# A change to a kernel

A Trainium2 kernel in raw Bass. Each change is traced through the code before it is run; then its result is given, and at the end why.

## The inputs

The reference program's inputs, by name, type and shape:

~~~text
x: float32 [1, 128, 256]
ctx_1024: float32 [1, 12544, 256]
mask_BxS2_ff1: float32 [1, 12544]
mask_BxSxS2_bk0: bool [1, 128, 12544]
L0_xattn_gamma_x: float32 [256]
L0_xattn_beta_x: float32 [256]
L0_xattn_gamma_l: float32 [256]
L0_xattn_beta_l: float32 [256]
L0_xattn_Wq: float32 [256, 512]
L0_xattn_Wkv: float32 [256, 1024]
L0_xattn_Wo: float32 [512, 256]
L0_attn_W_in: float32 [1024, 256]
L0_attn_conv_w: float32 [512, 1, 4]
L0_attn_conv_b: float32 [512]
L0_attn_A_log: float32 [512, 16]
L0_attn_D: float32 [512]
L0_attn_W_out: float32 [256, 512]
L0_ffn_shared_w1: float32 [256, 1024]
L0_ffn_shared_b1: float32 [1024]
L0_ffn_shared_w2: float32 [1024, 256]
L0_ffn_shared_b2: float32 [256]
L0_ffn_router_w: float32 [256, 8]
L0_ffn_router_b: float32 [8]
L0_ffn_exp_w1: float32 [8, 256, 1024]
L0_ffn_exp_b1: float32 [8, 1024]
L0_ffn_exp_w2: float32 [8, 1024, 256]
L0_ffn_exp_b2: float32 [8, 256]
L1_xattn_wq: float32 [256, 256]
L1_xattn_bq: float32 [256]
L1_xattn_wk: float32 [256, 256]
L1_xattn_bk: float32 [256]
L1_xattn_wv: float32 [256, 256]
L1_xattn_bv: float32 [256]
L1_attn_time_mix_k: float32 [1, 1, 256]
L1_attn_time_mix_v: float32 [1, 1, 256]
L1_attn_time_mix_r: float32 [1, 1, 256]
L1_attn_time_mix_g: float32 [1, 1, 256]
L1_attn_time_decay: float32 [16]
L1_attn_time_faaaa: float32 [16]
L1_attn_W_r: float32 [256, 256]
L1_attn_W_k: float32 [256, 256]
L1_attn_W_v: float32 [256, 256]
L1_attn_W_g: float32 [256, 256]
L1_attn_W_o: float32 [256, 256]
L1_attn_ln_w: float32 [256]
L1_attn_ln_b: float32 [256]
L1_ffn_W1: float32 [8, 256, 1024]
L1_ffn_b1: float32 [8, 1024]
L1_ffn_W2: float32 [8, 1024, 256]
L1_ffn_b2: float32 [8, 256]
L1_ffn_Wr: float32 [256, 8]
L1_ffn_br: float32 [8]
L2_xattn_ln_g: float32 [256]
L2_xattn_ln_b: float32 [256]
L2_xattn_w_in: float32 [1024, 256]
L2_xattn_wp_w1: float32 [128, 256]
L2_xattn_wp_b1: float32 [128]
L2_xattn_wp_ln_g: float32 [128]
L2_xattn_wp_ln_b: float32 [128]
L2_xattn_wp_w2: float32 [3, 128]
L2_xattn_wp_b2: float32 [3]
L2_xattn_w_out: float32 [256, 1024]
L2_xattn_b_out: float32 [256]
L2_attn_W_in: float32 [256, 1024]
L2_attn_W_conv: float32 [512, 1, 4]
L2_attn_b_conv: float32 [512]
L2_attn_W_xproj: float32 [512, 48]
L2_attn_W_dt: float32 [16, 512]
L2_attn_b_dt: float32 [512]
L2_attn_A_log: float32 [512, 16]
L2_attn_D: float32 [512]
L2_attn_W_out: float32 [512, 256]
L2_ffn_w1: float32 [256, 128]
L2_ffn_b1: float32 [128]
L2_ffn_w2: float32 [128, 8]
L2_ffn_b2: float32 [8]
L2_ffn_expert_W: float32 [8, 256, 256]
L2_ffn_expert_b: float32 [8, 256]
L3_attn_Wq: float32 [256, 256]
L3_attn_bq: float32 [256]
L3_attn_Wk: float32 [256, 256]
L3_attn_bk: float32 [256]
L3_attn_Wv: float32 [256, 256]
L3_attn_bv: float32 [256]
L3_ffn_W1: float32 [8, 256, 1024]
L3_ffn_b1: float32 [8, 1024]
L3_ffn_W2: float32 [8, 1024, 256]
L3_ffn_b2: float32 [8, 256]
~~~

## The kernel

This version passes the check below. Parts that the changes do not touch are left out, as marked.

~~~python
from contextlib import ExitStack
import numpy as np
import concourse.bass as bass
from concourse import mybir
P = 128
DIM = 256
DC = DIM // P
BANK = 512
EPS = 1e-5
ALU = mybir.AluOpType
ACT = mybir.ActivationFunctionType
AX = mybir.AxisListType
# ... lines 13 to 16 left out
TILES = 7
# ... lines 18 to 28 left out
    def sb(self, name, shape, dt=F32):
        return self.memory.enter_context(self.nc.sbuf_tensor(f"{self.name}_{name}", shape, dt))
# ... lines 31 to 33 left out
    def sem(self, name):
        if name not in self.sems:
            self.sems[name] = self.memory.enter_context(self.nc.semaphore(f"{self.name}_{name}"))
        return self.sems[name]
# ... lines 38 to 51 left out
    S.unstarted = []
def after(eng, sem, n):
    eng.wait_ge(sem, n + 1)
class Link:
    def __init__(self, eng, sem):
        self.eng, self.sem, self.n = eng, sem, 0
# ... lines 58 to 63 left out
        self.sem, self.total = sem, 0
# ... lines 65 to 67 left out
def run_ahead(eng, steps, first, both, second, started=False):
# ... lines 69 to 75 left out
def norm_vector(dve, link, S, tag, x, xn, w, rows=P):
# ... lines 77 to 84 left out
def norm_scalar(act, S, tag, w, rows=P):
    act.wait_ge(S.sem(tag + "_var"), 1)
    act.activation(w[:rows, 9:10], w[:rows, 8:9], ACT.Sqrt).then_inc(S.sem(tag + "_std"), 1)
def turn_tensor(pe, S, tag, xn, ps, ident, ready=None):
    pe.wait_ge(S.sem(ready or tag + "_xn"), 1)
    for c in range(DC):
        last = pe.transpose(ps[:, c * P:(c + 1) * P], xn[:, c * P:(c + 1) * P], ident[:, :])
# ... lines 92 to 116 left out
    act.activation(probs, probs, ACT.Exp, accum_out=w[:, 1:2]).then_inc(S.sem(tag + "_exp"), 1)
def l3_attn(nc, A, R):
    H, HD = 16, 16
    with Stage(nc, "l3a") as S:
        w = S.sb("w", [P, DC, 3 * DIM])
        bias = S.sb("bias", [P, 3 * DIM])
        xn, xT, nw = S.sb("xn", [P, DIM]), S.sb("xT", [P, DC, P]), S.sb("nw", [P, 16])
        qkv = S.sb("qkv", [P, 3 * DIM])
        qk, s, e, top = S.sb("qk", [P, DIM]), S.sb("s", [P, H]), S.sb("e", [P, H]), S.sb("top", [P, H])
        pt, pqk, pv = S.psum("pt"), S.psum("pqk"), S.psum("pv")
        loads = Loads(S.sem("weights"))
# ... lines 128 to 141 left out
                dve.wait_ge(S.sem("weights"), loads.total)
# ... lines 143 to 166 left out
                pe.wait_ge(S.sem("weights"), loads.total)
# ... lines 168 to 181 left out
        b1 = S.sb("b1", [P, E, FC])
# ... lines 183 to 185 left out
        steps = S.sb("steps", [P, 2, LIM])
# ... lines 187 to 191 left out
        pt, pm = S.psum("pt"), S.psum("pm")
        ph = [S.psum(f"ph{b}", 2) for b in range(2)]
        py = [S.psum(f"py{b}") for b in range(2)]
# ... lines 195 to 298 left out
    steps = R.keys // CHUNK // 2
    rows = A["ctx"].rearrange("(n t p) d -> n p t d", t=TILES, p=P)
    turned = R.nT.rearrange("c p (n k) -> n p c k", k=CHUNK)
# ... lines 302 to 309 left out
        pt = [S.psum(f"pt{b}", 4) for b in range(2)]
# ... lines 311 to 389 left out
def find_maximum(nc, S, A, R, heads, kc, per_chunk, qb, source, project, w_k, bias_k, top, masks, split, chunks, seed=None):
    nc = S.nc
    steps = R.keys // MAX_CHUNK // 2
    src = source.rearrange("c p (n k) -> n p c k", k=MAX_CHUNK)
    rope = project == "rope"
    mem = ExitStack()
    with mem:
        def sb(name, shape, dt=F32):
            return mem.enter_context(nc.sbuf_tensor(f"{S.name}_max_{name}", shape, dt))
# ... lines 399 to 422 left out
        sem = lambda n: S.counted("max_" + n)
        copied = {None: (), "key": (5,), "query_key": (2, 4, 6)}[masks]
# ... lines 425 to 428 left out
        per = [len(range(u, pairs, n_ps)) for u in range(n_ps)]
# ... lines 430 to 490 left out
                    dve.memset(top[:, :], -3.0e38).then_inc(sem("top"), 1)
                else:
                    dve.tensor_copy(top[:, :], seed[:, :]).then_inc(sem("top"), 1)
# ... lines 494 to 515 left out
                def maximum(b, i, pr):
                    u, j = pair_counts(b, i, pr)
                    if pr == 0:
                        after(dve, sem("top"), i * 2 + b + 1)
                    after(dve, sem(f"scores{u}"), j + 1)
                    dve.tensor_reduce(red[b][:, 2 * pr:2 * pr + 2], psc[u][:, :, 0:MAX_CHUNK], AX.X,
                                      ALU.max).then_inc(sem(f"scores_read{u}"), 1)
# ... lines 523 to 525 left out
                    after(dve, sem("top"), i * 2 + b + 1)
                    dve.tensor_tensor(top[:, :], top[:, :], red[1 - b][:, :], ALU.max).then_inc(sem("top"), 1)
# ... lines 528 to 558 left out
                    after(dve, sem("top"), 2 * steps + 2)
# ... lines 560 to 562 left out
                        sem("top"), 1)
                if copied:
                    after(dve, sem("top"), 2 * steps + 2 + len(copied))
                    dve.tensor_tensor(top[:, :], top[:, :], red[0][:, :], ALU.max).then_inc(sem("top"), 1)
# ... lines 567 to 741 left out
    for n, at in enumerate(QUARTERS):
# ... lines 743 to 745 left out
        self.S, self.rows = S, rows
# ... lines 747 to 767 left out
        def sb(name, shape, dt=F32):
            return mem.enter_context(nc.sbuf_tensor(f"{S.name}_att_{name}", shape, dt))
        self.S, self.masks, self.wide = S, masks, heads == 8
# ... lines 771 to 773 left out
        self.kt = [sb(f"kt{b}", [P, kc, CHUNK]) if self.wide else sb(f"kt{b}", [STACK + 3, 16, CHUNK], BF16)
                   for b in range(2)]
        self.kt_count = 16 * len(QUARTERS) if self.wide else 16 * len(PARTS_OF_K)
        self.vin = [sb(f"vin{b}", [P, DC, CHUNK] if project else [P, TILES, DIM]) for b in range(2)]
# ... lines 778 to 781 left out
        sem = lambda n: self.S.counted("att_" + n)
# ... lines 783 to 790 left out
def attend(nc, S, R, heads, per_chunk, q, chunks, w_v, bias_v, top, masks, O, sums, last_tile=None, side=None):
# ... lines 792 to 794 left out
    steps = R.keys // CHUNK // 2
    octets = heads // 8
    mem = ExitStack()
    project = w_v is not None
    kt, vin, kt_count = chunks.kt, chunks.vin, chunks.kt_count
    with mem:
        def sb(name, shape, dt=F32):
            return mem.enter_context(nc.sbuf_tensor(f"{S.name}_att_{name}", shape, dt))
# ... lines 803 to 806 left out
        pt = [sb(f"pt{b}", [P, 8, P]) for b in range(2)]
# ... lines 808 to 819 left out
        sem = lambda n: S.counted("att_" + n)
# ... lines 821 to 836 left out
        with nc.Block() as block:
# ... lines 838 to 937 left out
            def _(act):
                def exps(i, t, o):
# ... lines 940 to 946 left out
                    if masks == "key":
                        act.sem_inc(S.sem("exps_begun"), 1)
                        tile_ap = R.mask_col[:, bass.ds(i * per_body + t, 1)]
                        ins = act.activation(pt[u][:, :, :], psc[u][:, :, :].rearrange("p a (b q) -> p (a b) q", q=P),
                                             ACT.Exp, bias=tile_ap)
                    else:
                        ins = act.activation(pt[u][:, :, :], psc[u][:, :, :].rearrange("p a (b q) -> p (a b) q", q=P),
# ... lines 954 to 970 left out
            def _(pe):
# ... lines 972 to 977 left out
                def values(i, t):
                    b, s = t // TILES, t % TILES
                    vb, j = tile_counts(i, t)
                    after(pe, sem(f"vin{b}"), (i + 1) * 16)
                    after(pe, sem(f"v{vb}"), j)
                    for d in range(DC):
                        last = pe.matmul(pv[vb][:, 0:heads * vd], vin[b][:, d, s * P:(s + 1) * P], w_v[:, d, :],
                                         start=(d == 0), stop=(d == DC - 1))
                    last.then_inc(sem(f"v_proj{vb}"), 1)
                def scores(i, t, o, keys=None):
# ... lines 988 to 1015 left out
                def weigh(i, t, o, vals=None):
                    u, j = octet_counts(i, t, o)
                    vb, jv = tile_counts(i, t)
                    after(pe, sem(f"probs{u}"), j + 1)
                    if vals is None:
                        after(pe, sem(f"v{vb}"), jv + 1)
                    vv = v[vb] if vals is None else vals
                    for k in range(8):
                        h = 8 * o + k
                        if wide:
                            out = O[64 * (h % 2):64 * (h % 2) + vd, (h // 2) * P:(h // 2 + 1) * P]
                            lhs = vv[:, h, :]
                        else:
                            out = O[32 * (h % 4):32 * (h % 4) + vd + 1, (h // 4) * P:(h // 4 + 1) * P]
                            lhs = vv[:, h, :]
                        last = pe.matmul(out, lhs, pt[u][:, h // 2 + 4 * (h % 2) if wide else k, :], start=False, stop=False, skip_group_check=True)
                    done, n = weighed(i, t, o)
                    last.then_inc(done, 1)
                    if o == octets - 1 and t % TILES == TILES - 1 and vals is None:
                        after(pe, done, n + 1)
                        pe.sem_inc(sem(f"chunk_used{t // TILES}"), 1)
# ... lines 1037 to 1054 left out
                def body(i, last_body):
                    for n, (t, o) in enumerate(order):
                        if n + 1 < len(order):
                            start(i, *order[n + 1], last_body)
                        elif not last_body:
                            start(i + 1, *order[0], False)
                        weigh(i, t, o)
                        if t % TILES < 4:
                            side.project(pe, 2 * i + t // TILES, t % TILES)
# ... lines 1064 to 1066 left out
                if steps > 1:
                    with pe.Fori(0, steps - 1) as i:
                        body(i, False)
                body(steps - 1, True)
                if last_tile:
                    scores(steps, 0, 0, keys=last_tile[0])
                    weigh(steps, 0, 0, vals=last_tile[1])
# ... lines 1074 to 1084 stand in the diff
            return mem.enter_context(nc.sbuf_tensor(f"{S.name}_side_{name}", shape, dt))
        self.S, self.proj = S, proj
        self.xin, self.rest = sb("xin", [P, DC, CHUNK]), sb("rest", [P, DC, CHUNK])
        self.kp = sb("kp", [P, 3, DC, CHUNK], BF16)
        self.kf = self.xin
        if proj:
            self.w, self.bias = proj
            self.kf = sb("kf", [P, DC, CHUNK])
            self.px = mem.enter_context(nc.psum_tensor(f"{S.name}_side_px", [P, BANK], F32))
        self.src = A["ctxT"].rearrange("(c p) (n k) -> n p c k", p=P, k=CHUNK)
        self.dst = R.KS.rearrange("c p (n k) -> n p c k", k=CHUNK)
    def sem(self, n):
        return self.S.counted("side_" + n)
    def load(self, sp, m):
# ... lines 1099 to 1103 left out
        sp.dma_start(self.xin[:, :, :], self.src[bass.ds(m, 1)].squeeze(0)).then_inc(self.sem("xin"), 16)
    def spill(self, sp, m):
        after(sp, self.sem("low"), 2 * (m + 1) if self.proj else m + 1)
# ... lines 1107 to 1118 left out
    def evacuate(self, act, m, n):
# ... lines 1120 to 1123 left out
        act.activation(self.kf[:, c, side * SPLIT:(side + 1) * SPLIT], self.px[:, 0:SPLIT], ACT.Identity,
                       bias=self.bias[:, c:c + 1]).then_inc(self.sem("read"), 1)
# ... lines 1126 to 1158 left out
class Heads16:
    def __init__(self, nc, S, A, R, mem, masks, q_rows, proj):
        def sb(name, shape, dt=F32):
            return mem.enter_context(nc.sbuf_tensor(f"{S.name}_{name}", shape, dt))
        self.nc, self.S, self.A, self.R, self.keyed, self.proj = nc, S, A, R, masks == "key", proj
        self.q_rows = q_rows
        self.high = [sb(f"high{b}", [P, DC, CHUNK], BF16) for b in range(2)]
        self.vin = [sb(f"vin{b}", [P, DC, CHUNK] if self.keyed else [P, TILES, DIM]) for b in range(2)]
        self.kt = [sb(f"kt{b}", [STACK + 3, 16, CHUNK], BF16) for b in range(2)]
# ... lines 1168 to 1178 left out
    def sem(self, n):
        return self.S.counted("fl_" + n)
    def load_high(self, sp, i, b):
        src, sem = self.high_src[bass.ds(i * 2 + b, 1)].squeeze(0), self.sem(f"high{b}")
# ... lines 1183 to 1185 left out
    def load_values(self, sp, i, b):
        sp.dma_start(self.vin[b][:, :, :], self.v_src[bass.ds(i * 2 + b, 1)].squeeze(0)).then_inc(
            self.sem(f"vin{b}"), 16)
    def load_mask(self, sp, i, b):
        src = self.mask_src[bass.ds(i * 2 + b, 1)].squeeze(0)
        if self.keyed:
            sp.dma_start(self.mrow[b][:, :], src.broadcast_to([P, CHUNK])).then_inc(self.sem(f"mrow{b}"), 16)
        else:
            sp.dma_start(self.mq[b][:, :], src).then_inc(self.sem(f"mq{b}"), 16)
    def load_stack(self, sp, i, b):
        parts_to_rows(sp, self.kt[b], self.stack_src[bass.ds(i * 2 + b, 1)].squeeze(0), PARTS_OF_K,
                      self.sem(f"kt{b}"))
# ... lines 1198 to 1205 left out
    def ones_rows(self, act):
        for b in range(2):
            act.activation(self.kt[b][STACK:STACK + 3, :, :], self.R.ident[STACK:STACK + 3, 0:1].unsqueeze(
                2).broadcast_to([3, 16, CHUNK]), ACT.Copy, scale=0.0, bias=1.0)
    def run(self, q, qb, qb_turned, O):
        nc, S, R, keyed, sem, q_rows = self.nc, self.S, self.R, self.keyed, self.sem, self.q_rows
# ... lines 1212 to 1247 stand in the diff
                    def top_to_rows(i, b):
                        m = 2 * i + b
                        after(sp, sem("split"), m + 1)
                        if not isinstance(m, int) or m:
# ... lines 1252 to 1261 left out
                    def body(i, b):
                        m = 2 * i + b
                        i1, b1 = ahead(i, b, 1)
                        i2, b2 = ahead(i, b, 2)
                        if exists(i, b, 2):
                            after(sp, sem("max_read"), units * (m + 1))
                            sp.sem_inc(S.sem("high_begun"), 1)
                            self.load_high(sp, i2, b2)
# ... lines 1270 to 1281 stand in the diff
                    bodies(sp, body)
                @block.vector
                def _(dve):
                    dve.memset(zl[:, :], 0.0).then_inc(S.sem("constants"), 1)
                    dve.memset(zr[:, :], 0.0).then_inc(S.sem("constants"), 1)
                    for b in range(2):
                        dve.memset(v[b][:, :, :, 16:17], 1.0).then_inc(S.sem("constants"), 1)
                        dve.memset(top[b][:, :], -3.0e38).then_inc(S.sem("constants"), 1)
                    dve.memset(F[:, :], 1.0).then_inc(S.sem("constants"), 1)
# ... lines 1291 to 1295 left out
                    def mask_tiles(i, b):
                        after(dve, sem(f"mrow{b}"), i + 1)
                        dve.tensor_copy(self.mtile[b][:, :], mrow[b][:, :]).then_inc(sem(f"mtile{b}"), 1)
                    def maximum(i, b, x):
                        m = 2 * i + b
                        if x == 0:
                            after(dve, sem(f"mrow{b}"), (i + 1) * 16 if keyed else i + 1)
                            after(dve, sem("max_read"), units * m)
                            if not isinstance(m, int) or m > 1:
                                after(dve, sem("gap"), m - 1)
                        after(dve, sem(f"maxima{x % 2}"), units // 2 * m + x // 2 + 1)
                        dve.sem_inc(S.sem("max_begun"), 1)
                        dve.tensor_tensor_reduce(junk[x % 2][:, :, :], pm[x % 2][:, :, 0:SPLIT],
# ... lines 1309 to 1418 stand in the diff
                            after(pe, sem(f"high{b}"), (i + 1) * 48)
                        if not isinstance(m, int) or units * m + x > 1:
                            after(pe, sem("max_read"), units * m + x - 1)
                        c, g = x // 8, x % 8 // 2
                        for side, stationary in enumerate((qb, qb_turned)):
                            at = (32 * g + 64 * side) % P
                            last = pe.matmul(pm[x % 2][:, side, 0:SPLIT], stationary[c][at:at + 32, x % 8, :],
# ... lines 1426 to 1520 stand in the diff
                    if not keyed:
                        def copy_values(i, b):
                            after(pool, sem(f"vin{b}"), (i + 1) * 16)
                            pool.sem_inc(S.sem("copy_begun"), 1)
                            pool.tensor_copy(v[b][:, :, :, 0:16], vin[b][:, :, :].rearrange(
                                "p t (h d) -> p t h d", h=H)).then_inc(sem(f"v{b}"), 1)
# ... lines 1527 to 1533 stand in the diff
    with ExitStack() as mem:
        o_sb = mem.enter_context(nc.sbuf_tensor(f"{S.name}_o", [P, 4, P], F32))
        rec = mem.enter_context(nc.sbuf_tensor(f"{S.name}_rec", [P, 16], F32))
        out = mem.enter_context(nc.sbuf_tensor(f"{S.name}_out", [P, 16, 16], F32))
        ps = mem.enter_context(nc.psum_tensor(f"{S.name}_ops", [P, BANK], F32))
        with nc.Block() as block:
            @block.tensor
            def _(pe):
                pe.wait_ge(S.sem("o_copied"), 1)
                for s in range(4):
                    last = pe.transpose(ps[:, s * P:(s + 1) * P], o_sb[:, s, :], R.ident[:, :])
                last.then_inc(S.sem("o_turned"), 1)
            @block.vector
            def _(dve):
# ... lines 1548 to 1553 stand in the diff
                link(dve.tensor_tensor(out[:, :, :], rows[:, :, 0:16],
                                       rec[:, :].unsqueeze(2).broadcast_to([P, 16, 16]), ALU.mult))
                link(dve.tensor_tensor(R.x[:, :], R.x[:, :], out[:, :, :].rearrange("p h d -> p (h d)"), ALU.add))
def l3_xattn(nc, A, R):
    H = 16
    with Stage(nc, "l3x") as S:
# ... lines 1560 to 1563 left out
        R.ident16 = S.sb("ident16", [P, P], BF16)
        qT = S.sb("qT", [P, DC * P])
        q_rows = [S.sb(f"q_rows{b}", [STACK + 3, 16, P], BF16) for b in range(2)]
        O = S.psum("O")
        with ExitStack() as keep:
            heads = Heads16(nc, S, A, R, keep, "query_key", q_rows, None)
            with ExitStack() as mem:
                q = QueryRows(nc, S, mem, q_rows)
                pt = mem.enter_context(nc.psum_tensor("l3x_pt", [P, BANK], F32))
# ... lines 1573 to 1610 left out
def l1_xattn(nc, A, R):
    H = 16
    n_tiles = R.keys // P
    with Stage(nc, "l1x") as S:
# ... lines 1615 to 1619 left out
        bq, bv = S.sb("bq", [P, DC]), S.sb("bv", [P, DIM])
        qT = S.sb("qT", [P, DC * P])
        R.mask_col = S.sb("mask_col", [P, n_tiles])
        R.mask_bias = nc.dram_tensor("l1x_mask_bias", (1, R.keys), F32, kind="Internal").ap()
# ... lines 1624 to 1630 stand in the diff
            pt, pq, pm = [mem.enter_context(nc.psum_tensor(f"l1x_p{n}", [P, BANK], F32)) for n in range(3)]
            loads = Loads(S.sem("loads"))
            with nc.Block() as block:
                @block.sync
                def _(sp):
                    loads(sp.dma_start(mask[:, :], A["mask_row"]))
                    loads(sp.dma_start(hm[:, :], A["c_head16"]))
                    for n, name in enumerate(("wq", "wv")):
# ... lines 1639 to 1670 left out
                def _(pe):
# ... lines 1672 to 1677 left out
                    for o in range(DC):
                        for c in range(DC):
                            last = pe.matmul(pq[:, o * P:(o + 1) * P], w[:, 0, c, o * P:(o + 1) * P], xT[:, c, :],
# ... lines 1681 to 1687 stand in the diff
    with Stage(nc, "l0x") as S:
        q = S.sb("q", [P, KC, P])
        qb = [S.sb(f"qb{c}", [P, 2, P], BF16) for c in range(KC)]
        hm = S.sb("hm", [P, 2])
        top = S.sb("top", [P, H])
        wk, wv = S.sb("wk", [P, DC, INNER]), S.sb("wv", [P, DC, INNER])
        bias_k, bias_v = S.sb("bias_k", [P, KC]), S.sb("bias_v", [P, INNER])
        R.nbias_k = S.sb("nbias_k", [P, KC])
# ... lines 1696 to 1699 left out
        with ExitStack() as mem:
            def sb(name, shape, dt=F32):
                return mem.enter_context(nc.sbuf_tensor(f"l0x_{name}", shape, dt))
# ... lines 1703 to 1708 left out
            pq, pk, pv, pbk, pbv, ps0, ps1, pt = [
                mem.enter_context(nc.psum_tensor(f"l0x_p{n}", [P, BANK], F32)) for n in range(8)]
# ... lines 1711 to 1796 left out
        with ExitStack() as mem:
            chunks = KeyChunks(nc, S, A, R, mem, H, KC, R.KT, R.nT, True, None)
            find_maximum(nc, S, A, R, H, KC, 2, qb, R.nT, "rope", wk, bias_k, top, None, False, chunks, seed=ltop)
            O = S.psum("O")
# ... lines 1801 to 1803 left out
            def sb(name, shape, dt=F32):
                return mem.enter_context(nc.sbuf_tensor(f"l0x_{name}", shape, dt))
# ... lines 1806 to 1850 left out
def l2_xattn(nc, A, R):
    H, HD = 8, 128
# ... lines 1853 to 1855 left out
    steps = R.keys // CHUNK // 2
    with Stage(nc, "l2x") as S:
        w = S.sb("w", [P, DC, W])
        bias = S.sb("bias", [P, W])
# ... lines 1860 to 1864 left out
            def sb(name, shape, dt=F32):
                return mem.enter_context(nc.sbuf_tensor(f"l2x_{name}", shape, dt))
# ... lines 1867 to 1929 left out
            def sb(name, shape, dt=F32):
                return mem.enter_context(nc.sbuf_tensor(f"l2x_{name}", shape, dt))
# ... lines 1932 to 2097 left out
            def sb(name, shape, dt=F32):
                return mem.enter_context(nc.sbuf_tensor(f"l2x_{name}", shape, dt))
            b1, lg, lb = sb("b1", [H, HD]), sb("lg", [H, HD]), sb("lb", [H, HD])
# ... lines 2101 to 2246 left out
        last = dve.tensor_scalar(xc[:, c, :], pad[:, c, 0:P], taps[:, c, 0:1], None, ALU.mult)
# ... lines 2248 to 2254 left out
        last = dve.tensor_scalar(xc[:, c, :], xc[:, c, :], bias[:, c:c + 1], None, ALU.add)
# ... lines 2256 to 2291 left out
        pt, pi, pg, po = S.psum("pt"), S.psum("pi"), S.psum("pg"), S.psum("po")
        pd, py = S.psum("pd"), S.psum("py")
# ... lines 2294 to 2451 left out
    H, HD = 16, 16
# ... lines 2453 to 2470 left out
        pt, prk, pvg, po = S.psum("pt"), S.psum("prk"), S.psum("pvg"), S.psum("po")
# ... lines 2472 to 2601 left out
        b1, b1r = S.sb("b1", [P, E + 1, FC]), S.sb("b1r", [(E + 1) * FC, P])
# ... lines 2603 to 2610 left out
        pt, pm = S.psum("pt"), S.psum("pm")
        ph = [S.psum(f"ph{b}", 2) for b in range(2)]
        py = [S.psum(f"py{b}") for b in range(2)]
# ... lines 2614 to 2740 left out
        b1, b1r, b2 = S.sb("b1", [P, E, FC]), S.sb("b1r", [E * FC, P]), S.sb("b2", [E, DIM])
# ... lines 2742 to 2748 left out
        pt, pb = S.psum("pt"), S.psum("pb", 2)
        ph = [S.psum(f"ph{b}", 2) for b in range(2)]
        py = S.psum("py")
# ... lines 2752 to 2855 left out
        w1, b1, w2, b2 = S.sb("w1", [P, DC, HID]), S.sb("b1", [P, 1]), S.sb("w2", [P, E]), S.sb("b2", [P, E])
        we, be = S.sb("we", [P, E, DC, DIM]), S.sb("be", [E, DIM])
# ... lines 2858 to 2862 left out
        pt, ph, pl, po, py = [S.psum(n) for n in ("pt", "ph", "pl", "po", "py")]
# ... lines 2864 to 2937 left out
    count = np.broadcast_to(np.arange(32, dtype=f), (P, 32))
# ... lines 2939 to 2971 left out
    R = Residents()
    keys = A["ctx"].shape[0]
    R.keys = keys
    with ExitStack() as memory:
        def sb(name, shape, dt=F32):
            return memory.enter_context(nc.sbuf_tensor(name, shape, dt))
        R.x = sb("tokens", [P, DIM])
        R.ident = sb("ident", [P, P])
        R.count = sb("count", [P, 32])
        R.count8 = sb("count8", [P, 8])
        R.idx_down = sb("idx_down", [P, 8])
        R.nT = nc.dram_tensor("scratch_nT", (DC, P, keys), F32, kind="Internal").ap()
        R.KT = nc.dram_tensor("scratch_KT", (4, P, keys), F32, kind="Internal").ap()
# ... lines 2985 to 3030 left out
~~~

## The check

Each version is built for the chip and then run in the instruction-level simulator with its race detector on. The run must end, and the outputs must be finite and agree with the reference within bounds. A version can fail by a data race, a semaphore race, a deadlock, NaN or inf, wrong values, a read of memory that it has not written, or a refusal by the build. The simulator fills memory that was never written with NaN and refuses most reads of bytes that still belong to an earlier tile. The race detector takes semaphore waits and drains, with what follows from them, as order. Queue order serves between TensorE's matmuls and transposes, except in the row-tile case below; on another engine it does not order a compute instruction's write after an earlier compute instruction's read, whatever the distance. It also counts as data races, when nothing orders them, two engines on one PSUM bank and 32-partition quadrant, reads included; two matmuls from different row tiles of one tiling mode into one bank and quadrant; and two Pool instructions in which different Q7 cores both read or both write the same 16 partitions, the cores being counted from each operand's start partition. A wait on an engine's compute instruction covers its earlier compute instructions. Most reads of SBUF or PSUM bytes last written under another tensor's name are refused, padding included.

## Change 1, to the kernel above

~~~diff
--- before.py
+++ after.py
@@ -1074,11 +1074,11 @@
             @block.gpsimd
             def _(pool):
                 start_counts(pool, S)
-SLOTS = 4 * TILES
 SPLIT = CHUNK // 2
-HALF_UNITS = 8
-UNIT_SLOTS = tuple(n * SLOTS // 2 // HALF_UNITS for n in range(HALF_UNITS))
-GAP_SLOT, TURN_SLOT, FACTOR_SLOT = SLOTS // 2, 15, 19
+PAIRS = 2 * TILES
+AHEAD_UNITS = 10
+LATE_STEPS, EARLY_STEPS = (0, 0, 2, 2, 3, 3), (5, 5, 7, 7, 9, 9, 10, 10, 12, 12)
+GAP_STEP, TOP_PAIR, SPLIT_STEP, FACTOR_PAIR = 4, 6, 7, 9
 class SplitKeys:
     def __init__(self, nc, S, A, R, mem, proj):
         def sb(name, shape, dt=F32):
@@ -1212,36 +1212,62 @@
         H = 16
         C = R.keys // CHUNK
         steps = C // 2
-        per = SLOTS // 2
-        units = 2 * HALF_UNITS
+        units = 16
         high, vin, kt, mrow = self.high, self.vin, self.kt, self.mrow
         mem = ExitStack()
         def ahead(i, b, n):
             return i + (b + n) // 2, (b + n) % 2
         def exists(i, b, n):
             return not isinstance(i, int) or 2 * i + b + n < C
-        def bodies(eng, body):
-            with eng.Fori(0, steps - 1) as i:
-                body(i, 0)
-                body(i, 1)
+        def bodies(eng, body, unrolled=False):
+            if unrolled:
+                for i in range(steps - 1):
+                    body(i, 0)
+                    body(i, 1)
+            else:
+                with eng.Fori(0, steps - 1) as i:
+                    body(i, 0)
+                    body(i, 1)
             body(steps - 1, 0)
             body(steps - 1, 1)
+        def ring_items(more):
+            items = []
+            for j in range(PAIRS):
+                items += [("quad", 2 * j), ("quad", 2 * j + 1)]
+                if keyed and j % 2 == 0 and j // 2 + 1 < TILES:
+                    items.append(("values", j // 2 + 1))
+                elif keyed and j % 2 == 0 and more:
+                    items.append(("values", 0))
+                if not keyed and j == TOP_PAIR and more:
+                    items.append(("top", 0))
+                if j == FACTOR_PAIR and more:
+                    items.append(("factors", 0))
+            return items
+        full, short = ring_items(True), ring_items(False)
+        N = len(full)
+        first = 2 if keyed else 1
+        taken, filled, weighed = [S.sem(f"fl_{n}") for n in ("taken", "filled", "weighed")]
+        def place(i, b, item):
+            return (full if exists(i, b, 1) else short).index(item)
+        def unit_list(i, b, j):
+            found = [(*ahead(i, b, 1), AHEAD_UNITS + n) for n, at in enumerate(LATE_STEPS) if at == j and exists(i, b, 1)]
+            return found + [(*ahead(i, b, 2), n) for n, at in enumerate(EARLY_STEPS) if at == j and exists(i, b, 2)]
         with mem:
             def sb(name, shape, dt=F32):
                 return mem.enter_context(nc.sbuf_tensor(f"{S.name}_{name}", shape, dt))
             v = [sb(f"v{b}", [P, TILES, H, 17]) for b in range(2)]
-            pt = [sb(f"prob{u}", [P, 4, P]) for u in range(2)]
+            pt = [sb(f"prob{u}", [P, 4, P]) for u in range(4)]
             junk = [sb(f"junk{n}", [P, 2, SPLIT], BF16) for n in range(2)]
             top = [sb(f"top{b}", [P, H]) for b in range(2)]
             gap, fac, F = sb("gap", [P, H]), sb("fac", [P, H, 32]), sb("F", [P, BANK])
             topT, parts = sb("topT", [H, P]), sb("top_parts", [H, 3, P], BF16)
             zl, zr = sb("zl", [P, P], BF16), sb("zr", [P, BANK], BF16)
-            px = mem.enter_context(nc.psum_tensor(f"{S.name}_px", [P, BANK], F32))
-            sc = [mem.enter_context(nc.psum_tensor(f"{S.name}_sc{u}", [P, BANK], F32)) for u in range(2)]
+            ring = [mem.enter_context(nc.psum_tensor(f"{S.name}_ring{u}", [P, BANK], F32)) for u in range(3)]
             pm = [mem.enter_context(nc.psum_tensor(f"{S.name}_pm{u}", [P, 2, BANK], F32)) for u in range(2)]
             rows_dram = nc.dram_tensor(f"{S.name}_top_rows", (3, H, P), BF16, kind="Internal").ap()
+            top_at = DIM if keyed else 0
             if keyed:
-                w_v, bias_v = self.proj
+                w_v = self.proj
             with nc.Block() as block:
                 @block.sync
                 def _(sp):
@@ -1270,12 +1296,12 @@
                             self.load_mask(sp, i2, b2)
                         if exists(i, b, 1):
                             if keyed:
-                                after(sp, sem("v_proj"), TILES * m)
+                                after(sp, filled, N * m + full.index(("values", TILES - 1)) + 1)
                             else:
                                 after(sp, sem(f"v{b1}"), i1)
                             sp.sem_inc(S.sem("values_begun"), 1)
                             self.load_values(sp, i1, b1)
-                            after(sp, sem("weighed1"), per * m + 1)
+                            after(sp, weighed, PAIRS * m + 2)
                             sp.sem_inc(S.sem("stack_begun"), 1)
                             self.load_stack(sp, i1, b1)
                             top_to_rows(i1, b1)
@@ -1309,110 +1335,117 @@
                                                  mrow[b][:, :].rearrange("p (s k) -> p s k", s=2), 1.0,
                                                  top[1 - b][:, x:x + 1], ALU.add, ALU.max,
                                                  top[b][:, x:x + 1]).then_inc(sem("max_read"), 1)
-                    def split_top(i, b):
+                    def split_top(i, b, count):
                         m = 2 * i + b
                         k = 0
                         def link(ins):
                             nonlocal k
                             k += 1
                             ins.then_inc(sem("split_link"), 1)
-                            after(dve, sem("split_link"), m * 6 + k)
+                            after(dve, sem("split_link"), m * 5 + k)
                         after(dve, sem("rows_out"), m * 16)
-                        after(dve, sem("turned"), m + 1)
-                        link(dve.tensor_scalar(topT[:, :], px[0:H, 0:P], -1.0, None, ALU.mult))
-                        dve.sem_inc(sem("top_read"), 1)
+                        after(dve, taken, count)
                         for n in range(3):
                             link(dve.tensor_copy(parts[:, n, :], topT[:, :]))
                             if n < 2:
                                 link(dve.tensor_tensor(topT[:, :], topT[:, :], parts[:, n, :], ALU.subtract))
                         dve.sem_inc(sem("split"), 1)
-                    def value(i, b, t):
-                        m = 2 * i + b
-                        after(dve, sem("v_proj"), TILES * m + t + 1)
-                        dve.tensor_tensor(v[b][:, t, :, 0:16], px[:, 0:DIM].rearrange("p (h d) -> p h d", h=H),
-                                          bias_v[:, :].rearrange("p (h d) -> p h d", h=H), ALU.add).then_inc(
-                            sem("v_read"), 1)
                     if not keyed:
                         mask_bias(0, 0)
                         mask_bias(0, 1)
                         mask_tiles(0, 0)
                     for x in range(units):
                         maximum(0, 0, x)
-                    split_top(0, 0)
-                    for x in range(HALF_UNITS):
+                    split_top(0, 0, N - first + 1)
+                    for x in range(AHEAD_UNITS):
                         maximum(0, 1, x)
-                    if keyed:
-                        value(0, 0, 0)
                     dve.wait_ge(S.sem("zeroed"), 1)
                     def body(i, b):
                         m = 2 * i + b
                         i1, b1 = ahead(i, b, 1)
-                        after(dve, sem("weighed1"), per * m)
-                        after(dve, sem("F"), m)
+                        after(dve, weighed, PAIRS * m + 1)
+                        after(dve, taken, N * m + full.index(("factors", 0)) + 1)
                         dve.tensor_tensor(O[:, :], O[:, :], F[:, :], ALU.mult).then_inc(sem("rescaled"), 1)
                         if not keyed and exists(i, b, 1):
                             mask_tiles(i1, b1)
-                        for s in range(SLOTS):
-                            if s == GAP_SLOT and exists(i, b, 1):
+                        for j in range(PAIRS):
+                            if j == GAP_STEP and exists(i, b, 1):
                                 after(dve, sem("max_read"), units * (m + 2))
                                 dve.tensor_tensor(gap[:, :], top[b][:, :], top[b1][:, :], ALU.subtract).then_inc(
                                     sem("gap"), 1)
-                            if keyed and s % 4 == 1:
-                                if s // 4 + 1 < TILES:
-                                    value(i, b, s // 4 + 1)
-                                elif exists(i, b, 1):
-                                    value(i1, b1, 0)
-                            if s in UNIT_SLOTS and exists(i, b, 1):
-                                maximum(i1, b1, HALF_UNITS + UNIT_SLOTS.index(s))
-                            if s - SLOTS // 2 in UNIT_SLOTS and exists(i, b, 2):
-                                maximum(*ahead(i, b, 2), UNIT_SLOTS.index(s - SLOTS // 2))
-                            if s == TURN_SLOT and exists(i, b, 1):
-                                split_top(i1, b1)
-                            if s == 8 and not keyed and exists(i, b, 2):
+                            if j == GAP_STEP and not keyed and exists(i, b, 2):
                                 mask_bias(*ahead(i, b, 2))
+                            for unit in unit_list(i, b, j):
+                                maximum(*unit)
+                            if j == SPLIT_STEP and exists(i, b, 1):
+                                at = full.index(("values", TOP_PAIR // 2 + 1) if keyed else ("top", 0))
+                                split_top(i1, b1, N * (m + 1) + at + 1)
                     bodies(dve, body)
                 @block.scalar
                 def _(act):
-                    def weights(i, b, s):
+                    act.sem_inc(taken, N - first + 1)
+                    def quad(i, b, n, at):
                         m = 2 * i + b
-                        u, k = s % 2, s // 2
-                        after(act, sem(f"scores{u}"), m * per + k + 1)
-                        after(act, sem(f"weighed{u}"), m * per + k)
-                        into, scores = pt[u][:, :, :], sc[u][:, :].rearrange("p (k q) -> p k q", q=P)
+                        if n % 2 == 0:
+                            after(act, weighed, PAIRS * m + n // 2)
+                        after(act, filled, N * (m + 1) + at + 1)
+                        into, scores = pt[n % 4][:, :, :], ring[at % 3][:, :].rearrange("p (k q) -> p k q", q=P)
                         if keyed:
                             act.sem_inc(S.sem("exps_begun"), 1)
                             ins = act.activation(into, scores, ACT.Exp,
-                                                 bias=R.mask_col[:, bass.ds(m * TILES + s // 4, 1)])
+                                                 bias=R.mask_col[:, bass.ds(m * TILES + n // 4, 1)])
                         else:
                             ins = act.activation(into, scores, ACT.Exp)
-                        ins.then_inc(sem(f"probs{u}"), 1)
+                        ins.then_inc(taken, 1)
+                    def values(b, t, bank):
+                        return act.activation(v[b][:, t, :, 0:16], bank[:, 0:DIM].rearrange("p (h d) -> p h d", h=H),
+                                              ACT.Copy)
+                    def top_rows(bank):
+                        act.activation(topT[:, :], bank[0:H, top_at:top_at + P], ACT.Copy, scale=-1.0).then_inc(
+                            taken, 1)
+                    after(act, filled, N - first + 1)
+                    top_rows(ring[(N - first) % 3])
+                    if keyed:
+                        after(act, filled, N)
+                        values(0, 0, ring[(N - 1) % 3]).then_inc(taken, 1)
                     def body(i, b):
                         m = 2 * i + b
-                        for s in range(SLOTS):
-                            weights(i, b, s)
-                            if s == TURN_SLOT and exists(i, b, 1):
+                        i1, b1 = ahead(i, b, 1)
+                        for at, (kind, n) in enumerate(full if exists(i, b, 1) else short):
+                            if kind == "quad":
+                                quad(i, b, n, at)
+                            if kind == "quad" and n == 2 * FACTOR_PAIR - 3 and exists(i, b, 1):
                                 after(act, sem("gap"), m + 1)
                                 act.activation(fac[:, :, :], gap[:, :].unsqueeze(2).broadcast_to([P, H, 32]),
                                                ACT.Exp).then_inc(sem("fac"), 1)
-                            if s == FACTOR_SLOT and exists(i, b, 1):
+                            if kind != "quad":
+                                after(act, filled, N * (m + 1) + at + 1)
+                            if kind == "values":
+                                copied = values(b if n else b1, n, ring[at % 3])
+                            has_top = exists(i, b, 1) and (kind == "top" or (kind == "values" and n == TOP_PAIR // 2 + 1))
+                            if has_top:
+                                after(act, sem("split"), m + 1)
+                                top_rows(ring[at % 3])
+                            elif kind == "values":
+                                copied.then_inc(taken, 1)
+                            if kind == "factors":
                                 after(act, sem("rescaled"), m + 1)
-                                after(act, sem("factors"), m + 1)
-                                act.activation(F[:, :], px[:, :], ACT.Copy).then_inc(sem("F"), 1)
+                                act.activation(F[:, :], ring[at % 3][:, :], ACT.Copy).then_inc(taken, 1)
                     act.activation(fac[:, 0, 0:1], R.ident[:, 0:1], ACT.Exp)
                     bodies(act, body)
                 @block.tensor
                 def _(pe):
+                    pe.sem_inc(filled, N - first + 1)
+                    pe.sem_inc(weighed, 2)
                     pe.wait_ge(S.sem("constants"), 7)
                     pe.matmul(O[:, :], zl[:, :], zr[:, :], start=True, stop=True).then_inc(S.sem("zeroed"), 1)
-                    def value_unit(i, b, t):
-                        m = 2 * i + b
+                    def value_unit(i, b, t, bank):
                         if t == 0:
                             after(pe, sem(f"vin{b}"), (i + 1) * 16)
-                        after(pe, sem("v_read"), TILES * m + t)
                         for d in range(DC):
-                            last = pe.matmul(px[:, 0:DIM], vin[b][:, d, t * P:(t + 1) * P], w_v[:, d, :],
+                            last = pe.matmul(bank[:, 0:DIM], vin[b][:, d, t * P:(t + 1) * P], w_v[:, d, :],
                                              start=(d == 0), stop=(d == DC - 1))
-                        last.then_inc(sem("v_proj"), 1)
+                        return last
                     def max_unit(i, b, x):
                         m = 2 * i + b
                         if x == 0:
@@ -1426,95 +1459,88 @@
                                              high[b][at:at + 32, c, side * SPLIT:(side + 1) * SPLIT], start=True,
                                              stop=True)
                         last.then_inc(sem(f"maxima{x % 2}"), 1)
-                    def turn_top(i, b, values):
-                        m = 2 * i + b
-                        after(pe, sem("max_read"), units * (m + 1))
-                        if keyed:
-                            after(pe, sem("v_read"), values)
-                        after(pe, sem("F"), m - 1 if not isinstance(m, int) or m else 0)
-                        pe.transpose(px[0:H, 0:P], top[b][:, :], R.ident[:, :]).then_inc(sem("turned"), 1)
-                    def spread_factors(i, b, values):
-                        m = 2 * i + b
-                        after(pe, sem("fac"), m)
-                        if keyed:
-                            after(pe, sem("v_read"), values)
-                        else:
-                            after(pe, sem("top_read"), m + 1)
+                    def turn_top(i, b, bank):
+                        after(pe, sem("max_read"), units * (2 * i + b + 1))
+                        return pe.transpose(bank[0:H, top_at:top_at + P], top[b][:, :], R.ident[:, :])
+                    def spread_factors(bank):
                         for g in range(4):
-                            last = pe.matmul(px[:, g * P:(g + 1) * P],
+                            last = pe.matmul(bank[:, g * P:(g + 1) * P],
                                              fac[:, 4 * g:4 * g + 4, :].rearrange("p h d -> p (h d)"),
                                              R.ident[:, :], start=True, stop=True)
-                        last.then_inc(sem("factors"), 1)
-                    def scores(i, b, s):
-                        u, t = s % 2, s // 4
-                        if s == 0:
+                        return last
+                    def quad(i, b, n, bank):
+                        t = n // 4
+                        for k in range(4):
+                            h = 4 * (n % 4) + k
+                            last = pe.matmul(bank[:, k * P:(k + 1) * P], kt[b][:, h, t * P:(t + 1) * P],
+                                             q_rows[b][:, h, :], start=(k == 0), stop=(keyed and k == 3),
+                                             skip_group_check=True)
+                        if not keyed:
+                            last = pe.matmul(bank[:, :].rearrange("p (k q) -> p k q", q=P),
+                                             self.mtile[b][:, t * P:(t + 1) * P],
+                                             R.ident16[:, :].unsqueeze(1).broadcast_to([P, 4, P]), start=False,
+                                             stop=True, skip_group_check=True)
+                        return last
+                    def group(i, b, j):
+                        m = 2 * i + b
+                        i1, b1 = ahead(i, b, 1)
+                        at = place(i, b, ("quad", 2 * j))
+                        items = full if exists(i, b, 1) else short
+                        if j == 0:
                             after(pe, sem(f"kt{b}"), (i + 1) * 16 * len(PARTS_OF_K))
                             after(pe, sem(f"rows{b}"), (i + 1) * 16)
                             if not keyed:
                                 after(pe, sem(f"mtile{b}"), i + 1)
-                        for k in range(4):
-                            h = 4 * (s % 4) + k
-                            last = pe.matmul(sc[u][:, k * P:(k + 1) * P], kt[b][:, h, t * P:(t + 1) * P],
-                                             q_rows[b][:, h, :], start=(k == 0), stop=(keyed and k == 3),
-                                             skip_group_check=True)
-                        if not keyed:
-                            last = pe.matmul(sc[u][:, :].rearrange("p (k q) -> p k q", q=P),
-                                             self.mtile[b][:, t * P:(t + 1) * P],
-                                             R.ident16[:, :].unsqueeze(1).broadcast_to([P, 4, P]), start=False,
-                                             stop=True, skip_group_check=True)
-                        last.then_inc(sem(f"scores{u}"), 1)
-                    def weigh(i, b, s):
+                        after(pe, taken, N * (m + 1) + at - 1)
+                        for n in (2 * j, 2 * j + 1):
+                            quad(i, b, n, ring[(at + n - 2 * j) % 3]).then_inc(filled, 1)
+                        at += 2
+                        while at < len(items) and items[at][0] != "quad":
+                            kind, n = items[at]
+                            bank = ring[at % 3]
+                            after(pe, taken, N * (m + 1) + at - 2)
+                            if kind == "values":
+                                last = value_unit(i if n else i1, b if n else b1, n, bank)
+                            if exists(i, b, 1) and (kind == "top" or (kind == "values" and n == TOP_PAIR // 2 + 1)):
+                                last = turn_top(i1, b1, bank)
+                            if kind == "factors":
+                                after(pe, sem("fac"), m + 1)
+                                last = spread_factors(bank)
+                            last.then_inc(filled, 1)
+                            at += 1
+                    def weigh(i, b, j):
                         m = 2 * i + b
-                        u, t = s % 2, s // 4
-                        after(pe, sem(f"probs{u}"), m * per + s // 2 + 1)
-                        if keyed and s % 4 == 0:
-                            after(pe, sem("v_read"), TILES * m + t + 1)
-                        if s == 0:
+                        after(pe, taken, N * (m + 1) + place(i, b, ("quad", 2 * j + 1)) + 1)
+                        if j == 0:
                             if not keyed:
                                 after(pe, sem(f"v{b}"), i + 1)
                             after(pe, sem("rescaled"), m + 1)
-                        for k in range(4):
-                            last = pe.matmul(O[32 * k:32 * k + 17, s % 4 * P:(s % 4 + 1) * P],
-                                             v[b][:, t, 4 * (s % 4) + k, :], pt[u][:, k, :], start=False, stop=False,
-                                             skip_group_check=True)
-                        last.then_inc(sem(f"weighed{u}"), 1)
+                        for n in (2 * j, 2 * j + 1):
+                            for k in range(4):
+                                last = pe.matmul(O[32 * k:32 * k + 17, n % 4 * P:(n % 4 + 1) * P],
+                                                 v[b][:, n // 4, 4 * (n % 4) + k, :], pt[n % 4][:, k, :], start=False,
+                                                 stop=False, skip_group_check=True)
+                        last.then_inc(weighed, 1)
                     q.wait(pe)
                     for x in range(units):
                         max_unit(0, 0, x)
-                    turn_top(0, 0, 0)
-                    for x in range(HALF_UNITS):
+                    turn_top(0, 0, ring[(N - first) % 3]).then_inc(filled, 1)
+                    if keyed:
+                        value_unit(0, 0, 0, ring[(N - 1) % 3]).then_inc(filled, 1)
+                    for x in range(AHEAD_UNITS):
                         max_unit(0, 1, x)
-                    if keyed:
-                        after(pe, sem("top_read"), 1)
-                        value_unit(0, 0, 0)
-                    scores(0, 0, 0)
+                    group(0, 0, 0)
                     def body(i, b):
-                        m = 2 * i + b
                         i1, b1 = ahead(i, b, 1)
-                        for s in range(SLOTS):
-                            if s + 1 < SLOTS:
-                                scores(i, b, s + 1)
+                        for j in range(PAIRS):
+                            if j + 1 < PAIRS:
+                                group(i, b, j + 1)
                             elif exists(i, b, 1):
-                                scores(i1, b1, 0)
-                            if keyed and s % 4 == 1:
-                                t = s // 4
-                                if s > TURN_SLOT and exists(i, b, 1):
-                                    after(pe, sem("F" if s > FACTOR_SLOT else "top_read"),
-                                          m + 1 if s > FACTOR_SLOT else m + 2)
-                                if t + 1 < TILES:
-                                    value_unit(i, b, t + 1)
-                                elif exists(i, b, 1):
-                                    value_unit(i1, b1, 0)
-                            if s in UNIT_SLOTS and exists(i, b, 1):
-                                max_unit(i1, b1, HALF_UNITS + UNIT_SLOTS.index(s))
-                            if s - SLOTS // 2 in UNIT_SLOTS and exists(i, b, 2):
-                                max_unit(*ahead(i, b, 2), UNIT_SLOTS.index(s - SLOTS // 2))
-                            if s == TURN_SLOT and exists(i, b, 1):
-                                turn_top(i1, b1, TILES * m + s // 4 + 2)
-                            if s == FACTOR_SLOT and exists(i, b, 1):
-                                spread_factors(i1, b1, TILES * m + s // 4 + 2)
-                            weigh(i, b, s)
-                    bodies(pe, body)
+                                group(i1, b1, 0)
+                            for unit in unit_list(i, b, j):
+                                max_unit(*unit)
+                            weigh(i, b, j)
+                    bodies(pe, body, unrolled=True)
                 @block.gpsimd
                 def _(pool):
                     start_counts(pool, S)
@@ -1527,7 +1553,7 @@
                         copy_values(0, 0)
                         def body(i, b):
                             if exists(i, b, 1):
-                                after(pool, sem("weighed1"), per * (2 * i + b))
+                                after(pool, weighed, PAIRS * (2 * i + b) + 1)
                                 copy_values(*ahead(i, b, 1))
                         bodies(pool, body)
 def finish_heads16(nc, S, A, R, O, bias=None):
@@ -1548,6 +1574,8 @@
                 link = Link(dve, S.sem("finish_link"))
                 dve.tensor_copy(o_sb[:, :, :], O[:, :].rearrange("p (s q) -> p s q", s=4)).then_inc(
                     S.sem("o_copied"), 1)
+                if bias is not None:
+                    link(dve.tensor_tensor(R.x[:, :], R.x[:, :], bias[:, :], ALU.add))
                 dve.wait_ge(S.sem("o_turned"), 1)
                 rows = ps[:, :].rearrange("p (h f) -> p h f", f=32)
                 link(dve.reciprocal(rec[:, :], rows[:, :, 16]))
@@ -1624,7 +1652,7 @@
         q_rows = [S.sb(f"q_rows{b}", [STACK + 3, 16, P], BF16) for b in range(2)]
         O = S.psum("O")
         keep = S.memory.enter_context(ExitStack())
-        heads = Heads16(nc, S, A, R, keep, "key", q_rows, (w[:, 1, :, :], bv))
+        heads = Heads16(nc, S, A, R, keep, "key", q_rows, w[:, 1, :, :])
         with ExitStack() as mem:
             q = QueryRows(nc, S, mem, q_rows)
             mask = mem.enter_context(nc.sbuf_tensor("l1x_mask", [n_tiles, P], F32))
@@ -1681,7 +1709,7 @@
                                              start=(c == 0), stop=(c == DC - 1))
                     last.then_inc(S.sem("q_proj"), 1)
         heads.run(q, qb, qb_turned, O)
-        finish_heads16(nc, S, A, R, O)
+        finish_heads16(nc, S, A, R, O, bias=bv)
 def l0_xattn(nc, A, R):
     H, HD, KC = 8, 64, 4
     INNER = H * HD
~~~

### Trace

1. Hunks in order.
- Constants: `PAIRS` = 14, `AHEAD_UNITS` = 10, step tables.
- `run` setup: `ring_items`, `place`, `unit_list`; semaphores `taken`, `filled`, `weighed`; `pt` 2 to 4 slots; `px` and `sc` become three `ring` banks; `proj` becomes `w_v`.
- Sync: waits on `filled` and `weighed`.
- DVE: `split_top` loses its PSUM read (5 links), `value` goes, schedule by pair.
- ACT: takes quads, values, top and factors from the ring.
- PE: `group` fills the ring, `weigh` goes by pair, body unrolled.
- Pool: wait on `weighed`.
- `finish_heads16`: bias added to `R.x`; `l1_xattn` passes `bv`.

2. The item lists. Keyed full: 28 quads, values 1..6 after pairs 0,2,..,10, values 0 after pair 12, factors after pair 9, so N = 36. Query_key full: 28 + top + factors = 30. Both divide by 3, so `ring[at % 3]` continues across bodies. The short list occurs only in the last body, and every cross-body index names an earlier body, which is full.

3. Space. PSUM: ring 3, `pm` 2 x 2, `O` 1, in all 8 banks; before it was px 1 + sc 2 + 4 + 1, also 8. SBUF grows by two `[P,4,P]` fp32 slots, 4 KiB per partition; the total cannot be formed from the printed lines.

4. Does the hand-made offset count correctly? ACT starts with `act.sem_inc(taken, N - first + 1)`: keyed 35, then top_rows 36, values 37 = N+1. Query_key: 30, then 31 = N+1. PE gives `filled` the same way. Item `at` of body m therefore completes at N(m+1)+at+2, and `after(..., N * (m + 1) + at + 1)` waits for exactly that. Only ACT increments `taken`, and only PE increments `filled` and `weighed`, so no two engines can meet one wait.

5. Ring reuse on PE. With g = N(m+1)+at, a pair at `at` needs items g-3 and g-2 taken: `taken` >= g. The code `after(pe, taken, N * (m + 1) + at - 1)` waits for g. An extra item needs g-3: `at - 2` waits for g-1, correct. First trip keyed: top sits in ring[34%3] = 1, values 0 in ring[2]. Pair 0 uses rings 0 and 1 and waits for 36, which is top_rows. Values 1 (at = 2) waits for 37, which is values 0. No bank has PE writing while ACT reads, and DVE no longer touches these banks.

6. One bank holds values 4 and the top, keyed. Columns 0:256 and `top_at` = 256:384 are disjoint. `turn_top` comes after the value group has finished, so clearing the bits (the Trainium skill's PSUM page: bits, not data) harms nothing. The next quad's k = 0 matmul starts with M = 128, so all four quadrants are cleared, and k = 1..3 overwrite. `filled` is incremented by the last transpose; ACT's `taken` by top_rows, behind the values copy. In the short list `exists` is false on both engines, and `copied.then_inc(taken, 1)` counts the item. The count holds.

7. `pt` slots. `weighed` starts at 2. Quad 2j waits for 14m+j+1, that is, pairs through j-2 finished; slots 2j%4 and 2j%4+1 were last read by pair j-2. For j = 0, m = 1: at least 15, so 13 pairs, through pair 12; slots 0 and 1 were last read by pair 12 of the previous body (24%4 = 0). Exact.

8. Could PE and ACT lock? Step j issues group(j+1) before weigh(j). Group(j+1) needs at most quad 2j+1 taken, and ACT needs weigh(j-2) for that, already issued. Factors: group 9 at step 8 waits for `fac`, which ACT writes after quad 15, filled at step 6; ACT waits for `gap`, DVE step 4, which needs max units issued at PE steps 0..3. Top: group 6 at step 5 waits for 16(m+2) maxima, finished at DVE step 3. ACT's `split` wait for m+1 names chunk m, split one body earlier; for m = 0 the prologue's. DVE's split at step 7 needs the top item, which ACT reaches after quad 13. Each wait points backwards.

9. Maximum order. PE and DVE use the same `unit_list`: chunk m+1 units 10..15 at steps 0,0,2,2,3,3, then chunk m+2 units 0..9 at steps 5..12. Prologue: 16, then 10. Unit 0 of chunk m+2 waits for gap m+1, written at step 4. The last two bodies drop late and early units by `exists`, alike for integers and loop variables.

10. Sync and loads. Values load: `filled` >= N*m + 28 + 2 keyed, values 6 of the body before; at m = 0 this is 30 against an initial 35. `vin[b1]` was last read there. Stack load: `weighed` >= 14m+3 means pair 0 of body m finished, after all quads reading `kt[b1]`. The rest of `top_to_rows` is not printed.

11. Moved data. `topT` is now written by ACT after `split` m+1 and read by DVE after `taken`; the link count of 5 matches three copies and two subtractions, each waited for. `parts` waits for `rows_out`. F: DVE's first read follows `zeroed`, whose PE matmul waited for all seven constants; later reads wait for factors of body m-1, and ACT rewrites after `rescaled` m+1. `fac`: its dummy write precedes quads whose `taken` PE waited for, and ACT then waits for `weighed` before quad 14, so the rewrite is ordered. `gap` is rewritten only after ACT's F copy, which follows the `fac` read.

12. `v`. Values t follow pair 2t-2 on ACT; weigh(2t) waits for quad 4t+1, later on ACT, so the wait covers them. Tile 0 comes in the body before. The rewrite of `v[b1]` follows weigh waits of body m. For query_key, Pool waits for 14m+2, all earlier pairs. Column 16 stays the memset ones.

13. Moved mask work: `mask_bias` for chunk m+2 at step 4 comes after gap's wait for all maxima of m+1, which covers readers of `mrow[b]`. Its body is left out.

14. Operands. ACT copies read PSUM and write SBUF fp32; top_rows uses Copy with `scale=-1.0`, giving the old negation. Nothing on Pool touches PSUM.

15. Is the bias still right? Weights divided by their sum add to 1, so adding `bv` after normalising equals adding it to each value. `R.x + bias` and the later `R.x + out` both pass `link`, so the second reads the finished first. `bv` is a stage tensor `[P, DIM]`; its load line is left out, though DVE read it before.

16. Forecast: no fault was found. The riskiest access is PE's refill of a ring bank while ACT may still read it, closed by `after(pe, taken, N * (m + 1) + at - 1)`. Remaining doubt rests on the unprinted lines of `top_to_rows` and `mask_bias`, and on SBUF space. A pass is expected.

Verdict before the run: it passes the check (chance of passing: 82 in 100).

### Result

The version passed the check. It also gave the right result on a Trainium2 chip.

## Why change 1 passed

A near version failed with a semaphore race:

~~~text
SemaphoreRace: Activation (I-4162) increments semaphore 186:l1x_fl_taken from 36 to 37 and is not ordered after DVE (I-3804)'s wait for it >= 36, which can be met by Pool (I-9631) (incremented it to 35) and also by this update: on hardware the wait may pass after either.
~~~

From that version to this one (the hunks that bear on the fault; 10 others are left out):

~~~diff
--- before.py
+++ after.py
@@ -1247,4 +1247,5 @@
         N = len(full)
         first = 2 if keyed else 1
+        taken, filled, weighed = [S.sem(f"fl_{n}") for n in ("taken", "filled", "weighed")]
         def place(i, b, item):
             return (full if exists(i, b, 1) else short).index(item)
@@ -1344,5 +1345,5 @@
                             after(dve, sem("split_link"), m * 5 + k)
                         after(dve, sem("rows_out"), m * 16)
-                        after(dve, sem("taken"), taken)
+                        after(dve, taken, count)
                         for n in range(3):
                             link(dve.tensor_copy(parts[:, n, :], topT[:, :]))
@@ -1383,10 +1384,10 @@
                 @block.scalar
                 def _(act):
-                    act.sem_inc(sem("taken"), N - first)
+                    act.sem_inc(taken, N - first + 1)
                     def quad(i, b, n, at):
                         m = 2 * i + b
                         if n % 2 == 0:
-                            after(act, sem("weighed"), PAIRS * m + n // 2)
-                        after(act, sem("filled"), N * (m + 1) + at + 1)
+                            after(act, weighed, PAIRS * m + n // 2)
+                        after(act, filled, N * (m + 1) + at + 1)
                         into, scores = pt[n % 4][:, :, :], ring[at % 3][:, :].rearrange("p (k q) -> p k q", q=P)
                         if keyed:
@@ -1402,10 +1403,10 @@
                     def top_rows(bank):
                         act.activation(topT[:, :], bank[0:H, top_at:top_at + P], ACT.Copy, scale=-1.0).then_inc(
-                            sem("taken"), 1)
-                    after(act, sem("filled"), N - first + 1)
+                            taken, 1)
+                    after(act, filled, N - first + 1)
                     top_rows(ring[(N - first) % 3])
                     if keyed:
-                        after(act, sem("filled"), N)
-                        values(0, 0, ring[(N - 1) % 3]).then_inc(sem("taken"), 1)
+                        after(act, filled, N)
+                        values(0, 0, ring[(N - 1) % 3]).then_inc(taken, 1)
                     def body(i, b):
                         m = 2 * i + b
@@ -1427,14 +1428,14 @@
                                 top_rows(ring[at % 3])
                             elif kind == "values":
-                                copied.then_inc(sem("taken"), 1)
+                                copied.then_inc(taken, 1)
                             if kind == "factors":
                                 after(act, sem("rescaled"), m + 1)
-                                act.activation(F[:, :], ring[at % 3][:, :], ACT.Copy).then_inc(sem("taken"), 1)
+                                act.activation(F[:, :], ring[at % 3][:, :], ACT.Copy).then_inc(taken, 1)
                     act.activation(fac[:, 0, 0:1], R.ident[:, 0:1], ACT.Exp)
                     bodies(act, body)
                 @block.tensor
                 def _(pe):
-                    pe.sem_inc(sem("filled"), N - first)
-                    pe.sem_inc(sem("weighed"), 1)
+                    pe.sem_inc(filled, N - first + 1)
+                    pe.sem_inc(weighed, 2)
                     pe.wait_ge(S.sem("constants"), 7)
                     pe.matmul(O[:, :], zl[:, :], zr[:, :], start=True, stop=True).then_inc(S.sem("zeroed"), 1)
~~~

The likeliest break is the offset of `taken`. Keyed, N - first + 1 = 35: ACT adds all 35 itself with `act.sem_inc(taken, N - first + 1)`, `top_rows` makes 36 and `values(0, 0, ...)` 37. `after(dve, taken, count)` in `split_top(0, 0, N - first + 1)` waits for 36. With `taken` from `S.sem`, one engine raises the count, so 36 means `top_rows` alone.

The near version took it from `sem("taken")`, a counted semaphore, and ACT added only `N - first`, 34. The message shows the missing 1 coming from Pool, which brought it to 35 (the printed `start_counts(pool, S)` is likely where; its body is left out). Nothing ordered that increment against ACT's. Then 36 can be Pool plus `top_rows`, or `top_rows` plus `values` with Pool late. Activation I-4162, 36 to 37, is likely that `values` copy; DVE I-3804 likely the `split_top` wait.

The deciding rule is the message's: a wait must not be one that can also be met by an increment it did not count and that is ordered neither after the wait nor after the increments it counted. `filled` and `weighed` had the same split and were moved to PE alone. In either order `top_rows` is done at 36, so harm on a chip is not shown; no chip run of the near version is given.

The trace in hindsight. Step 4 decided it: it counted 35, 36, 37 and named one incrementing engine per semaphore, the very property the near version lacked. It did not mention that Pool also increments a counted semaphore; the message shows that for `taken`.

Step 8 is false in "Group(j+1) needs at most quad 2j+1 taken". Keyed, values 6 is item 28 and waits for item 25, the factors, whose ACT copy also waits for `rescaled`. That wait still points backwards, as `rescaled` comes at the start of the DVE body.

The pass settles the doubts of steps 3, 13 and 16 on SBUF space, `mask_bias` and `top_to_rows`; those, and the `bv` load in step 15, rested on left-out lines.

To carry over. When a hand-made offset is added to a semaphore that another engine also starts, list every incrementer: if one is unordered, a threshold can be met by different sums, so let one engine add the whole offset on a semaphore of its own.
